# A change to a kernel

A Trainium2 kernel in Tile for eight cores. Each change is traced through the code before it is run; then its result is given, and at the end why.

## The inputs

From the reference program:

~~~python
kernel_name = 'mk_adaln_d1_jaxref_r8_d33931'
~~~

The reference program's inputs, by name, type and shape, before any split over the cores:

~~~text
L0_attn_x: bfloat16 [2, 1024, 256]
L0_attn_weight_qkv: bfloat16 [3072, 256]
L0_attn_weight_proj: bfloat16 [256, 2048]
L0_ffn_SU_ug: bfloat16 [256]
L0_ffn_SU_dp: bfloat16 [1024]
L0_ffn_Wscale_ug: bfloat16 [2048]
L0_ffn_Wscale_dp: bfloat16 [256]
L0_ffn_W_up: bfloat16 [1024, 256]
L0_ffn_W_gate: bfloat16 [1024, 256]
L0_ffn_W_down: bfloat16 [256, 1024]
L0_c: bfloat16 [2, 256]
L0_wmod: bfloat16 [256, 1536]
~~~

## The kernel

This version passes the check below.

~~~python
import contextlib
import numpy as np
import ml_dtypes
import concourse.bass as bass
from concourse import mybir
BF = mybir.dt.bfloat16
F32 = mybir.dt.float32
ALU = mybir.AluOpType
ACTF = mybir.ActivationFunctionType
G8 = [list(range(8))]
SCALE = 1.0 / float(np.sqrt(128.0))
def input_shard_spec():
    all8 = ("core_a", "core_b", "hbm")
    grp = ("core_b", "hbm")
    return {
        "L0_attn_x": ("core_a", None, None),
        "L0_c": ("core_a", None),
        "L0_attn_weight_qkv": (grp, None),
        "L0_attn_weight_proj": (None, grp),
        "L0_ffn_W_up": (all8, None),
        "L0_ffn_W_gate": (all8, None),
        "L0_ffn_W_down": (all8, None),
    }
def _hadamard(n):
    h = np.ones((1, 1), np.float32)
    while h.shape[0] < n:
        h = np.block([[h, h], [h, -h]])
    return h
def _consts():
    had = _hadamard(128)
    k = np.arange(128)
    mask = np.where(k[None, :] >= k[:, None], 3.0e38, 0.0).astype(np.float32)
    sel = np.zeros((128, 4, 128), np.float32)
    for r in range(8):
        for p in range(16):
            for blk in range(4):
                sel[r * 16 + p, blk, (r // 4) * 64 + blk * 16 + p] = 1.0
    return np.concatenate([mask, had, -had, sel.reshape(128, 512)], axis=1).astype(ml_dtypes.bfloat16)
def kernel(tc, ins, outs):
    nc = tc.nc
    out = outs[0]
    iddram = nc.inline_tensor(np.eye(128, dtype=np.float32).astype(ml_dtypes.bfloat16), name="kident")
    cdram = nc.inline_tensor(_consts(), name="kconsts")
    with contextlib.ExitStack() as es:
        cp = es.enter_context(tc.tile_pool(name="const", bufs=1))
        wk = es.enter_context(tc.tile_pool(name="work", bufs=2))
        wo = es.enter_context(tc.tile_pool(name="wo", bufs=3))
        ep = es.enter_context(tc.tile_pool(name="ep", bufs=1))
        pp = es.enter_context(tc.tile_pool(name="pp", bufs=6))
        psS = es.enter_context(tc.psum_pool(name="psS", bufs=2))
        psO = es.enter_context(tc.psum_pool(name="psO", bufs=4))
        psM = es.enter_context(tc.psum_pool(name="psM", bufs=2))
        ms = contextlib.ExitStack()
        ms.enter_context(tc.manual_schedule())
        def mps(name="m", dt=F32, w=512):
            return psM.tile([128, w], dt, name=name, tag="m")
        def sps(name="s", dt=F32, w=512):
            return psS.tile([128, w], dt, name=name, tag="s")
        def ops(name="o", dt=F32, w=258):
            return psO.tile([128, w], dt, name=name, tag="o")
        xt = cp.tile([128, 8, 256], BF, name="xt")
        xr = ins["L0_attn_x"][0].rearrange("(t p) f -> p t f", p=128)
        cc2 = cp.tile([128, 2], BF, name="cc2")
        ident = cp.tile([128, 128], BF, name="ident")
        wm = cp.tile([128, 2, 1536], BF, name="wm")
        wmr = ins["L0_wmod"].rearrange("(t p) f -> p t f", p=128)
        wq = cp.tile([128, 6, 256], BF, name="wq")
        kc = cp.tile([128, 896], BF, name="kc")
        mask = kc[:, 0:128]
        had = kc[:, 128:256]
        nhad = kc[:, 256:384]
        sel = kc[:, 384:896].rearrange("p (b t) -> p b t", b=4)
        rows = cp.tile([14, 128], BF, name="rows")
        wug = cp.tile([128, 2, 256], BF, name="wug")
        wdn = cp.tile([32, 1024], BF, name="wdn")
        wp = cp.tile([128, 2, 512], BF, name="wp")
        nc.sync.dma_start(out=xt[:, 0:2, :], in_=xr[:, 0:2, :])
        nc.sync.dma_start(out=cc2[:], in_=ins["L0_c"][0].rearrange("(t p) -> p t", p=128))
        nc.sync.dma_start(out=xt[:, 2:4, :], in_=xr[:, 2:4, :])
        nc.sync.dma_start(out=ident[:], in_=iddram[:, :])
        nc.sync.dma_start(out=wq[:], in_=ins["L0_attn_weight_qkv"].rearrange("(t p) f -> p t f", p=128))
        nc.sync.dma_start(out=wm[:, :, 0:512], in_=wmr[:, :, 0:512])
        nc.sync.dma_start(out=xt[:, 4:8, :], in_=xr[:, 4:8, :])
        nc.sync.dma_start(out=kc[:], in_=cdram[:, :])
        nc.sync.dma_start(out=wm[:, :, 512:1536], in_=wmr[:, :, 512:1536])
        nc.sync.dma_start(out=rows[0:8, :], in_=ins["L0_ffn_SU_dp"].rearrange("(t f) -> t f", f=128))
        nc.sync.dma_start(out=rows[8:10, :], in_=ins["L0_ffn_SU_ug"].rearrange("(t f) -> t f", f=128))
        nc.sync.dma_start(out=rows[10:12, :], in_=ins["L0_ffn_Wscale_dp"].rearrange("(t f) -> t f", f=128))
        pid = nc.sync.partition_id()
        ws = ins["L0_ffn_Wscale_ug"].rearrange("(u t f) -> u t f", u=2, f=128)
        nc.sync.dma_start(out=rows[12:14, :], in_=ws[:, bass.ds(pid, 1), :].rearrange("u t f -> (u t) f"))
        nc.sync.dma_start(out=wp[:], in_=ins["L0_attn_weight_proj"].rearrange("(t p) f -> p t f", p=128))
        nc.sync.dma_start(out=wug[:, 0, :], in_=ins["L0_ffn_W_up"][:, :])
        nc.sync.dma_start(out=wug[:, 1, :], in_=ins["L0_ffn_W_gate"][:, :])
        nc.sync.dma_start(out=wdn[:], in_=ins["L0_ffn_W_down"][:, :])
        wrm = cp.tile([128, 512], BF, name="wrm")
        nc.vector.memset(wrm[:], 0.0)
        tl = cp.tile([128, 1], F32, name="tl")
        nc.scalar.activation(tl[:], wrm[:, 0:1], ACTF.Tanh)
        vS = cp.tile([128, 8, 130], BF, name="vS")
        nc.vector.memset(vS[:, :, 128:130], 1.0)
        wps = mps("warm")
        def warm(n, w=512):
            for _ in range(n):
                nc.tensor.matmul(wps[:, 0:w], lhsT=wrm[:, 0:128], rhs=wrm[:, 0:w], start=True, stop=True)
        warm(9)
        stats = cp.tile([128, 8, 6], F32, name="stats")
        mv = cp.tile([128, 8, 2], F32, name="mv")
        rstd = cp.tile([128, 8], F32, name="rstd")
        ve = cp.tile([128, 8], F32, name="ve")
        nhalf = cp.tile([128, 8], F32, name="nhalf")
        nc.gpsimd.memset(nhalf[:], -0.5)
        nmr = cp.tile([128, 8], F32, name="nmr")
        xn = cp.tile([128, 8, 256], BF, name="xn")
        hT = cp.tile([128, 2, 1024], BF, name="hT")
        qT = cp.tile([128, 8, 4, 128], BF, name="qT")
        kT = cp.tile([128, 1024], BF, name="kT")
        wqT = cp.tile([128, 2, 768], BF, name="wqT")
        modT = cp.tile([128, 12], F32, name="modT")
        g1a = cp.tile([128, 2], F32, name="g1a")
        def ln_stats(j, n=2):
            for t in range(2 * j, 2 * j + n):
                nc.vector.bn_stats(stats[:, t, :], xt[:, t, :])
            for t in range(2 * j, 2 * j + n):
                nc.vector.bn_aggr(mv[:, t, :], stats[:, t, :])
            s = slice(2 * j, 2 * j + n)
            nc.vector.tensor_scalar(ve[:, s], mv[:, s, 1], 1e-5, None, ALU.add)
            nc.gpsimd.tensor_tensor(rstd[:, s], ve[:, s], nhalf[:, s], ALU.pow)
        def norm_dve(t):
            nc.vector.tensor_scalar(xn[:, t, :], xt[:, t, :], mv[:, t, 0:1], rstd[:, t:t + 1], ALU.subtract, ALU.mult)
        def norm_act(t):
            nc.vector.scalar_tensor_tensor(nmr[:, t:t + 1], mv[:, t, 0:1], -1.0, rstd[:, t:t + 1], ALU.mult, ALU.mult)
            nc.scalar.activation(xn[:, t, :], xt[:, t, :], ACTF.Identity, scale=rstd[:, t:t + 1], bias=nmr[:, t:t + 1])
        def ln_transpose(j):
            p0 = ops("xT", BF, 256)
            p1 = ops("xT", BF, 256)
            for u in range(2):
                for f, ps in ((0, p0), (1, p1)):
                    nc.tensor.transpose(ps[:, u * 128:u * 128 + 128], xn[:, 2 * j + u, f * 128:f * 128 + 128], ident[:])
            nc.scalar.activation(hT[:, 0, j * 256:j * 256 + 256], p0[:], ACTF.Identity, scale=g1a[:, 0:1], bias=modT[:, 0:1])
            nc.vector.tensor_scalar(hT[:, 1, j * 256:j * 256 + 256], p1[:], g1a[:, 1:2], modT[:, 1:2], ALU.mult, ALU.add)
        def k_half(hf):
            tok = slice(hf * 512, hf * 512 + 512)
            ps = ops("k", F32, 512)
            for t in range(2):
                nc.tensor.matmul(ps[:], lhsT=wqT[:, t, 512:640], rhs=hT[:, t, tok], start=(t == 0), stop=(t == 1))
            nc.scalar.copy(kT[:, tok], ps[:])
        def q_half(hf, h):
            tok = slice(hf * 512, hf * 512 + 512)
            ps = ops("q", F32, 512)
            for t in range(2):
                nc.tensor.matmul(ps[:], lhsT=wqT[:, t, h * 128:h * 128 + 128], rhs=hT[:, t, tok], start=(t == 0), stop=(t == 1))
            dst = qT[:, 4 * hf:4 * hf + 4, h, :]
            src = ps[:].rearrange("p (b q) -> p b q", b=4)
            if hf == 0 or h != 3:
                nc.scalar.copy(dst, src)
            else:
                nc.vector.tensor_copy(dst, src)
        def v_half(hf):
            ps = ops("v", F32, 512)
            for m in range(4):
                for t in range(2):
                    nc.tensor.matmul(ps[:, m * 128:m * 128 + 128], lhsT=hT[:, t, hf * 512 + m * 128:hf * 512 + m * 128 + 128], rhs=wqT[:, t, 640:768], start=(t == 0), stop=(t == 1))
            nc.vector.tensor_copy(vS[:, 4 * hf:4 * hf + 4, 0:128], ps[:].rearrange("p (m d) -> p m d", m=4))
        ln_stats(0)
        ch = cp.tile([128, 2], F32, name="ch")
        nc.vector.tensor_scalar(ch[:], cc2[:], 0.5, None, ALU.mult)
        th = cp.tile([128, 2], F32, name="th")
        nc.scalar.activation(th[:], cc2[:], ACTF.Tanh, scale=0.5)
        scT = cp.tile([128, 2], BF, name="scT")
        nc.vector.scalar_tensor_tensor(scT[:], th[:], 1.0, ch[:], ALU.add, ALU.mult)
        ps = mps("mod1")
        ln_stats(1)
        pws = []
        for t in range(2):
            pw = sps("wt", BF, 768)
            for m in range(6):
                nc.tensor.transpose(pw[:, m * 128:m * 128 + 128], wq[:, m, t * 128:t * 128 + 128], ident[:])
            pws.append(pw)
        norm_act(1)
        norm_dve(0)
        nc.scalar.copy(wqT[:, 0, :], pws[0][:])
        for o in range(4):
            for t in range(2):
                nc.tensor.matmul(ps[:, o:o + 1], lhsT=wm[:, t, o * 128:o * 128 + 128], rhs=scT[:, t:t + 1], start=(t == 0), stop=(t == 1))
        norm_dve(2)
        norm_dve(3)
        nc.vector.tensor_scalar(g1a[:], ps[:, 2:4], 1.0, None, ALU.add)
        nc.vector.tensor_copy(modT[:, 0:4], ps[:, 0:4])
        nc.vector.tensor_copy(wqT[:, 1, :], pws[1][:])
        ln_transpose(0)
        warm(1)
        ln_transpose(1)
        warm(1)
        ln_stats(2)
        ln_stats(3)
        for t in range(4, 8):
            norm_dve(t)
        k_half(0)
        q_half(0, 0)
        q_half(0, 1)
        q_half(0, 2)
        q_half(0, 3)
        v_half(0)
        ln_transpose(2)
        ln_transpose(3)
        vec = cp.tile([128, 14], F32, name="vec")
        def t_vec():
            ps = mps("vt", BF, 16)
            nc.tensor.transpose(ps[:, 0:14], rows[:], ident[0:14, 0:14])
            nc.vector.tensor_copy(vec[:], ps[:, 0:14])
        def clamp_gate(dst, src, tmp):
            nc.gpsimd.tensor_scalar(tmp, src, 0.0, 2.0, ALU.is_ge, ALU.mult)
            nc.gpsimd.tensor_scalar(tmp, tmp, -1.0, None, ALU.add)
            nc.gpsimd.tensor_tensor(dst, src, tmp, ALU.mult)
            nc.gpsimd.tensor_scalar(dst, dst, 0.25, None, ALU.max)
            nc.gpsimd.tensor_tensor(dst, dst, tmp, ALU.mult)
        def diag(dst, col):
            nc.gpsimd.tensor_tensor(dst, ident[:], col.broadcast_to([128, 128]), ALU.mult)
        gate = cp.tile([128, 12], F32, name="gate")
        gtmp = cp.tile([128, 12], F32, name="gtmp")
        dga = cp.tile([128, 2, 128], BF, name="dga")
        pay = cp.tile([128, 784], BF, name="pay")
        nc.vector.memset(pay[:, 780:784], 0.0)
        def t_mod():
            ps = mps("mod2")
            for o in range(4, 12):
                for t in range(2):
                    nc.tensor.matmul(ps[:, o:o + 1], lhsT=wm[:, t, o * 128:o * 128 + 128], rhs=scT[:, t:t + 1], start=(t == 0), stop=(t == 1))
            nc.vector.tensor_copy(modT[:, 4:12], ps[:, 4:12])
            clamp_gate(gate[:, 4:12], modT[:, 4:12], gtmp[:, 4:12])
            for t in range(2):
                diag(dga[:, t, :], gate[:, 4 + t:5 + t])
        def t_payx():
            gw = wk.tile([128, 6], F32, name="gw")
            nc.gpsimd.tensor_scalar(gw[:, 0:2], modT[:, 8:10], 1.0, None, ALU.add)
            nc.gpsimd.tensor_copy(gw[:, 2:4], modT[:, 6:8])
            nc.gpsimd.tensor_tensor(gw[:, 4:6], gate[:, 10:12], vec[:, 10:12], ALU.mult)
            nc.gpsimd.tensor_copy(pay[:, 768:774], gw[:])
            nc.gpsimd.tensor_tensor(pay[:, 774:780], gw[:], pay[:, 768:774], ALU.subtract)
        wpT = cp.tile([128, 4, 256], BF, name="wpT")
        def t_wp(pr):
            ps = mps("wpt")
            for h in range(2):
                for t in range(2):
                    nc.tensor.matmul(ps[:, h * 256 + t * 128:h * 256 + t * 128 + 128], lhsT=wp[:, t, (2 * pr + h) * 128:(2 * pr + h) * 128 + 128], rhs=dga[:, t, :], start=True, stop=True)
            nc.scalar.copy(wpT[:, 2 * pr:2 * pr + 2, :], ps[:].rearrange("p (h f) -> p h f", h=2))
        dg = cp.tile([128, 2, 128], BF, name="dg")
        wt1 = cp.tile([128, 2, 256], BF, name="wt1")
        wd1 = cp.tile([128, 256], BF, name="wd1")
        bt = [cp.tile([128, 8, 32], F32, name="bt%d" % s) for s in range(4)]
        wall = cp.tile([128, 8, 784], BF, name="wall")
        def t_dg():
            for u in range(2):
                diag(dg[:, u, :], vec[:, 12 + u:13 + u])
        def t_wt1():
            ps = mps("wt1p")
            for t in range(2):
                for u in range(2):
                    nc.tensor.matmul(ps[:, t * 256 + u * 128:t * 256 + u * 128 + 128], lhsT=wug[:, u, t * 128:t * 128 + 128], rhs=dg[:, u, :], start=True, stop=True)
            nc.scalar.copy(wt1[:], ps[:].rearrange("p (t f) -> p t f", t=2))
        def t_wdt():
            ps = mps("wdt", BF, 256)
            for b in range(8):
                nc.tensor.transpose(ps[:, b * 32:b * 32 + 32], wdn[:, b * 128:b * 128 + 128], ident[0:32, 0:32])
            nc.vector.tensor_copy(wd1[:], ps[:])
        def t_wh():
            ps = mps("wh")
            for a in range(2):
                for t in range(2):
                    nc.tensor.matmul(ps[:, a * 256:a * 256 + 256], lhsT=(nhad if a == 1 and t == 1 else had), rhs=wt1[:, t, :], start=(t == 0), stop=(t == 1))
            for a in range(2):
                nc.vector.tensor_scalar(pay[:, a * 256:a * 256 + 256], ps[:, a * 256:a * 256 + 256], vec[:, 8 + a:9 + a], 1.0 / 16.0, ALU.mult, ALU.mult)
        def t_wdh():
            ps = mps("wdh", F32, 256)
            nc.tensor.matmul(ps[:], lhsT=had, rhs=wd1[:], start=True, stop=True)
            nc.vector.tensor_scalar(bt[0][:].rearrange("p b o -> p (b o)"), ps[:], 1.0 / 32.0, None, ALU.mult)
            for s in range(3):
                src = bt[s][:].rearrange("p (a c d) o -> p c a (d o)", c=2, d=1 << s)
                dst = bt[s + 1][:].rearrange("p (a c d) o -> p c a (d o)", c=2, d=1 << s)
                nc.gpsimd.tensor_tensor(dst[:, 0], src[:, 0], src[:, 1], ALU.add)
                nc.gpsimd.tensor_tensor(dst[:, 1], src[:, 0], src[:, 1], ALU.subtract)
            nc.gpsimd.tensor_tensor(pay[:, 512:768].rearrange("p (b o) -> p b o", b=8), bt[3][:], vec[:, 0:8].unsqueeze(2).broadcast_to([128, 8, 32]), ALU.mult)
        def exch(dst, src, **pat):
            with tc.collective(replica_groups=G8, shared_outs=[dst], sems=1) as cc:
                (recv,) = cc.sems
                inc = cc.remote_dma_broadcast_einops(dst, src, remote_sem=recv, **pat)
                cc.wait_inc(recv, inc, acquire=[dst])
        def t_wgather():
            exch(wall[:], pay[:], repeat="R p f -> S p R f")
        GB = cp.tile([128, 256], F32, name="GB")
        gcol = cp.tile([128, 2, 4, 64], BF, name="gcol")
        mx = cp.tile([128, 2, 4], F32, name="mx")
        def t_gcol():
            nc.vector.tensor_tensor(mx[:], wall[:, 0:8:4, 768:772], wall[:, 0:8:4, 774:778], ALU.add)
            for b in range(2):
                for hl in range(2):
                    nc.gpsimd.tensor_copy(gcol[:, b, 2 * hl:2 * hl + 2], wall[:, 4 * b, 772 + 6 * hl:774 + 6 * hl].unsqueeze(2).broadcast_to([128, 2, 64]))
        def t_GB():
            ps = mps("gb", F32, 256)
            for b in range(2):
                for t in range(2):
                    for hl in range(2):
                        nc.tensor.matmul(ps[64 * b:64 * b + 64, t * 128:t * 128 + 128], lhsT=gcol[:, b, 2 * hl + t, :], rhs=ident[:], start=(hl == 0), stop=(hl == 1))
            nc.scalar.copy(GB[:], ps[:])
        rl = cp.tile([128, 8, 4], F32, name="rl")
        part = [cp.tile([128, 4, 256], BF, name="part%d" % c) for c in range(2)]
        rec = [cp.tile([128, 1024], BF, name="rec%d" % c) for c in range(2)]
        order = [3, 0, 1, 4, 2, 5, 6, 7]
        units = []
        for i in order:
            ks = list(range(i))
            ks.insert((i + 1) // 2, i)
            for n, k in enumerate(ks):
                units.append((i, k, n == 0, n == len(ks) - 1))
        P = {}
        O = {}
        def emit_qk(u):
            i, k, first, last = units[u]
            s = sps()
            nc.tensor.matmul(s[:], lhsT=kT[:, k * 128:k * 128 + 128], rhs=qT[:, i].rearrange("p h q -> p (h q)"), start=True, stop=True)
            p = pp.tile([128, 4, 128], BF, name="p", tag="p")
            nc.scalar.activation(p[:].rearrange("p h q -> p (h q)"), s[:], ACTF.Exp, scale=SCALE)
            if k == i:
                nc.vector.tensor_tensor(p[:], p[:], mask.unsqueeze(1).broadcast_to([128, 4, 128]), ALU.min)
            P[u] = p
        def emit_pv(u):
            i, k, first, last = units[u]
            if first:
                O[i] = [ops(), ops()]
            p = P.pop(u)
            for h in range(4):
                o = O[i][h // 2]
                nc.tensor.matmul(o[:, (h % 2) * 129:(h % 2) * 129 + 129], lhsT=p[:, h, :], rhs=vS[:, k, 0:129], start=(first and h % 2 == 0), stop=(last and h % 2 == 1), skip_group_check=True)
            if last:
                on = wo.tile([128, 4, 128], BF, name="on", tag="on")
                for j in range(2):
                    ov = O[i][j][:].rearrange("p (h d) -> p h d", h=2)
                    nc.vector.reciprocal(rl[:, i, 2 * j:2 * j + 2], ov[:, :, 128])
                    nc.vector.tensor_tensor(on[:, 2 * j:2 * j + 2, :], ov[:, :, 0:128], rl[:, i, 2 * j:2 * j + 2].unsqueeze(2).broadcast_to([128, 2, 128]), ALU.mult)
                return on
        def emit_tr(i, on):
            pt = mps("oT", BF)
            for h in range(4):
                nc.tensor.transpose(pt[:, h * 128:h * 128 + 128], on[:, h, :], ident[:])
            ot = wk.tile([128, 4, 128], BF, name="ot", tag="ot")
            nc.vector.tensor_copy(ot[:].rearrange("p h q -> p (h q)"), pt[:])
            return ot
        def emit_proj(i, ot):
            pj = mps("pj", F32, 256)
            for h in range(4):
                nc.tensor.matmul(pj[:], lhsT=ot[:, h, :], rhs=wpT[:, h, :], start=(h == 0), stop=(h == 3))
            nc.vector.scalar_tensor_tensor(part[i // 4][:, i % 4, :], xt[:, i, :], 0.25, pj[:], ALU.mult, ALU.add)
        def finish_last(i, on):
            ots = []
            for j in range(2):
                pt = mps("oT", BF, 256)
                for h in range(2):
                    nc.tensor.transpose(pt[:, h * 128:h * 128 + 128], on[:, 2 * j + h, :], ident[:])
                ot = wk.tile([128, 2, 128], BF, name="otl", tag="otl")
                (nc.scalar.copy if j == 0 else nc.vector.tensor_copy)(ot[:].rearrange("p h q -> p (h q)"), pt[:])
                ots.append(ot)
            pj = ops("pj", F32, 256)
            for h in range(4):
                nc.tensor.matmul(pj[:], lhsT=ots[h // 2][:, h % 2, :], rhs=wpT[:, h, :], start=(h == 0), stop=(h == 3))
            nc.vector.scalar_tensor_tensor(part[i // 4][:, i % 4, :], xt[:, i, :], 0.25, pj[:], ALU.mult, ALU.add)
        okc = cp.tile([128, 8, 4], F32, name="okc")
        oks = cp.tile([128, 1], F32, name="oks")
        okb = cp.tile([128, 1], BF, name="okb")
        onec = cp.tile([128, 128], BF, name="onec")
        nc.gpsimd.memset(onec[:], 1.0)
        def check_sums():
            nc.vector.tensor_scalar(okc[:], rl[:], 1e-20, None, ALU.is_ge)
            nc.vector.scalar_tensor_tensor(okc[:], rl[:], 1e20, okc[:], ALU.is_le, ALU.mult)
            nc.vector.reduce_sum(oks[:], okc[:].rearrange("p b h -> p (b h)"), axis=mybir.AxisListType.X)
            nc.vector.tensor_copy(okb[:], oks[:])
        badf = cp.tile([128, 1], BF, name="badf")
        def count_bad():
            pc = ops("cnt", F32, 2)
            nc.tensor.matmul(pc[:, 0:1], lhsT=onec[:], rhs=okb[:], start=True, stop=True)
            nc.vector.tensor_scalar(badf[:], pc[:, 0:1], 4095.5, None, ALU.is_lt)
        def put_flag(yo):
            nc.gpsimd.tensor_copy(yo[:, 256:258], badf[:].broadcast_to([128, 2]))
        class Ffn:
            def __init__(self, c):
                self.c = c
            def sel(self):
                px = mps("x1", F32, 256)
                rv = rec[self.c][:].rearrange("p (b f) -> p b f", b=4)
                for b in range(4):
                    nc.tensor.matmul(px[:], lhsT=sel[:, b, :], rhs=rv[:, b, :], start=(b == 0), stop=(b == 3))
                st = wk.tile([128, 6], F32, name="st", tag="st")
                m2 = wk.tile([128, 4], F32, name="m2", tag="m2")
                nc.vector.bn_stats(st[:], px[:])
                nc.vector.bn_aggr(m2[:, 0:2], st[:])
                nc.vector.tensor_scalar(m2[:, 3:4], m2[:, 1:2], 1e-5, None, ALU.add)
                nc.gpsimd.tensor_tensor(m2[:, 2:3], m2[:, 3:4], nhalf[:, 0:1], ALU.pow)
                self.px, self.m2 = px, m2
            def norm(self):
                px, m2 = self.px, self.m2
                self.xn2 = wk.tile([128, 256], BF, name="xn2", tag="xn2")
                nc.vector.tensor_scalar(self.xn2[:], px[:], m2[:, 0:1], m2[:, 2:3], ALU.subtract, ALU.mult)
            def copy_x1(self):
                self.x1 = wk.tile([128, 256], F32, name="x1", tag="x1")
                nc.scalar.copy(self.x1[:], self.px[:])
            def tr(self):
                pts = [mps("x2T", BF, 128), ops("x2T", BF, 128)]
                for t in range(2):
                    nc.tensor.transpose(pts[t][:], self.xn2[:, t * 128:t * 128 + 128], ident[:])
                self.h2 = wk.tile([128, 2, 128], BF, name="h2", tag="h2")
                for t in range(2):
                    for b in range(2):
                        wx = mx[:, b, :]
                        src = pts[t][:, b * 64:b * 64 + 64]
                        dst = self.h2[:, t, b * 64:b * 64 + 64]
                        if t == 0:
                            nc.scalar.activation(dst, src, ACTF.Identity, scale=wx[:, t:t + 1], bias=wx[:, 2 + t:3 + t])
                        else:
                            nc.vector.tensor_scalar(dst, src, wx[:, t:t + 1], wx[:, 2 + t:3 + t], ALU.mult, ALU.add)
                self.copy_x1()
                self.gT = wk.tile([128, 8, 128], BF, name="gT", tag="gT")
            def _ug(self, dst, n, off):
                for r in range(2):
                    for t in range(2):
                        nc.tensor.matmul(dst[:, r * 128:r * 128 + 128], lhsT=wall[:, 2 * n + r, t * 256 + off:t * 256 + off + 128], rhs=self.h2[:, t, :], start=(t == 0), stop=(t == 1))
            def gate_mm(self, n):
                self.pg = sps("pg", F32, 256)
                self._ug(self.pg, n, 128)
            def gate(self, n):
                self.gate_mm(n)
                self.gate_act()
            def gate_act(self):
                self.sg = wo.tile([128, 256], F32, name="sg", tag="sg")
                nc.scalar.activation(self.sg[:], self.pg[:], ACTF.Silu)
            def up(self, n):
                pu = ops("pu", F32, 256)
                self._ug(pu, n, 0)
                nc.vector.tensor_tensor(self.gT[:, 2 * n:2 * n + 2, :].rearrange("p r q -> p (r q)"), self.sg[:], pu[:], ALU.mult)
            def down(self, n):
                if n == 0:
                    self.py = ops("py", F32, 256)
                py = self.py
                for k in (2 * n, 2 * n + 1):
                    nc.tensor.matmul(py[:].rearrange("p (r o) -> p r o", r=8), lhsT=self.gT[:, k, :], rhs=wall[:, :, 512 + k * 32:544 + k * 32], start=(k == 0), stop=(k == 7))
            def fin(self):
                    py = self.py
                    y1 = wk.tile([128, 256], F32, name="y1", tag="y1")
                    nc.vector.tensor_tensor(y1[:], py[:], GB[:], ALU.mult)
                    self.yo = wk.tile([128, 258], BF, name="yo", tag="yo")
                    eng = nc.gpsimd if self.c == 0 else nc.vector
                    eng.tensor_tensor(self.yo[:, 0:256], y1[:], self.x1[:], ALU.add)
            def gather(self, flag=False):
                c = self.c
                w = 258 if flag else 256
                ev = ep.tile([128, 8, w], BF, name="ev%d" % c, tag="ev%d" % c)
                exch(ev[:], self.yo[:, 0:w], repeat="R p f -> S p R f")
                for b in range(2):
                    dst = out[b, c * 512:c * 512 + 512, :].rearrange("(q r) f -> q r f", r=8)
                    nc.sync.dma_start(out=dst, in_=ev[b * 64:b * 64 + 64, :, 0:256])
                return ev
        fa, fb = Ffn(0), Ffn(1)
        nu = len(units)
        todo = {u: [] for u in range(nu + 12)}
        def at(u, f):
            todo[u].append(f)
        at(0, lambda: k_half(1))
        at(0, lambda: q_half(1, 0))
        at(1, t_vec)
        at(1, t_mod)
        at(1, t_dg)
        at(1, lambda: q_half(1, 1))
        at(2, lambda: q_half(1, 2))
        at(3, lambda: q_half(1, 3))
        at(3, lambda: v_half(1))
        at(4, t_wdt)
        at(5, lambda: t_wp(0))
        at(6, lambda: t_wp(1))
        at(7, t_wdh)
        at(9, t_wt1)
        at(10, t_payx)
        at(11, t_wh)
        at(13, t_wgather)
        at(27, t_gcol)
        at(27, fa.sel)
        at(28, fa.norm)
        at(30, t_GB)
        at(31, fa.tr)
        emit_qk(0)
        emit_qk(1)
        for u in range(nu):
            if u + 2 < nu:
                emit_qk(u + 2)
            on = emit_pv(u)
            if on is not None:
                i = units[u][0]
                cell = {}
                def f_tr(i=i, on=on, cell=cell):
                    cell["ot"] = emit_tr(i, on)
                def f_pj(i=i, cell=cell):
                    emit_proj(i, cell["ot"])
                if u < nu - 1:
                    at(u + 3, f_tr)
                    at(u + 6, f_pj)
                    if i == 2:
                        at(u + 6, lambda: exch(rec[0][:], part[0][:].rearrange("p b f -> p (b f)"), rearrange="R (p S) f -> S (R p) f"))
                else:
                    last = (lambda: finish_last(i, on),)
            for f in todo[u]:
                f()
        for u in range(nu, nu + 12):
            for f in todo[u]:
                f()
        fa.gate_mm(0)
        last[0]()
        exch(rec[1][:], part[1][:].rearrange("p b f -> p (b f)"), rearrange="R (p S) f -> S (R p) f")
        fa.gate_act()
        fa.up(0)
        fa.gate(1)
        fa.up(1)
        fa.gate(2)
        fa.up(2)
        fa.gate(3)
        fa.up(3)
        for n in range(4):
            fa.down(n)
        fb.sel()
        fa.fin()
        fb.norm()
        for _ in range(4):
            nc.tensor.matmul(fa.px[:], lhsT=wrm[:, 0:128], rhs=wrm[:, 0:256], start=True, stop=True)
        fb.tr()
        check_sums()
        count_bad()
        put_flag(fa.yo)
        ev = fa.gather(flag=True)
        for n in range(4):
            fb.gate(n)
            fb.up(n)
        for n in range(4):
            fb.down(n)
        fb.fin()
        fb.gather()
        flag = cp.tile([1, 8], mybir.dt.int32, name="flag")
        fsum = cp.tile([1, 8], F32, name="fsum")
        nc.gpsimd.tensor_copy(fsum[:], ev[0:1, :, 256])
        for w in (4, 2, 1):
            nc.gpsimd.tensor_tensor(fsum[:, 0:w], fsum[:, 0:w], fsum[:, w:2 * w], ALU.add)
        nc.gpsimd.tensor_copy(flag[:], fsum[:])
        ms.close()
        sl = es.enter_context(tc.tile_pool(name="slow", bufs=2))
        rv = nc.values_load(flag[0:1, 0:1], min_val=0, max_val=8)
        with tc.If(rv > 0, preferred_fallthrough_block=False):
            mk = sl.tile([128, 128], F32, name="mk", tag="mk")
            pm = mps("mk", BF, 128)
            nc.tensor.transpose(pm[:], mask, ident[:])
            nc.vector.tensor_scalar(mk[:], pm[:], 1.5e38, 2.0, ALU.subtract, ALU.mult)
            for i in range(8):
                n = i + 1
                on = wo.tile([128, 4, 128], BF, name="on", tag="on")
                for h in range(4):
                    sc = sl.tile([128, 1024], F32, name="sc", tag="sc")
                    for k0 in range(0, n, 4):
                        w = min(4, n - k0) * 128
                        ps = sps("ss")
                        nc.tensor.matmul(ps[:, 0:w], lhsT=qT[:, i, h, :], rhs=kT[:, k0 * 128:k0 * 128 + w], start=True, stop=True)
                        nc.scalar.copy(sc[:, k0 * 128:k0 * 128 + w], ps[:, 0:w])
                    nc.vector.tensor_tensor(sc[:, i * 128:n * 128], sc[:, i * 128:n * 128], mk[:], ALU.min)
                    rm = sl.tile([128, 2], F32, name="rm", tag="rm")
                    nc.vector.reduce_max(rm[:, 0:1], sc[:, 0:n * 128], axis=mybir.AxisListType.X)
                    nc.vector.tensor_scalar(rm[:, 1:2], rm[:, 0:1], -SCALE, None, ALU.mult)
                    pe = sl.tile([128, 1024], BF, name="pe", tag="pe")
                    nc.scalar.activation(pe[:, 0:n * 128], sc[:, 0:n * 128], ACTF.Exp, scale=SCALE, bias=rm[:, 1:2])
                    pt = sps("pt", BF, 1024)
                    for k in range(n):
                        nc.tensor.transpose(pt[:, k * 128:k * 128 + 128], pe[:, k * 128:k * 128 + 128], ident[:])
                    pq = sl.tile([128, 1024], BF, name="pq", tag="pq")
                    nc.vector.tensor_copy(pq[:, 0:n * 128], pt[:, 0:n * 128])
                    o = ops("os", F32, 129)
                    for k in range(n):
                        nc.tensor.matmul(o[:], lhsT=pq[:, k * 128:k * 128 + 128], rhs=vS[:, k, 0:129], start=(k == 0), stop=(k == n - 1))
                    rs = sl.tile([128, 1], F32, name="rs", tag="rs")
                    nc.vector.reciprocal(rs[:], o[:, 128:129])
                    nc.vector.tensor_scalar(on[:, h, :], o[:, 0:128], rs[:], None, ALU.mult)
                emit_proj(i, emit_tr(i, on))
            for c in range(2):
                exch(rec[c][:], part[c][:].rearrange("p b f -> p (b f)"), rearrange="R (p S) f -> S (R p) f")
            for f in (Ffn(0), Ffn(1)):
                f.sel()
                f.norm()
                f.tr()
                for n in range(4):
                    f.gate(n)
                    f.up(n)
                for n in range(4):
                    f.down(n)
                f.fin()
                f.gather()
~~~

## The check

Each version is built for the chip and then run in the instruction-level simulator with its race detector on. The run must end, and the outputs must be finite and agree with the reference within bounds. A version can fail by a data race, a semaphore race, a deadlock, NaN or inf, wrong values, a read of memory that it has not written, or a refusal by the build. The simulator fills memory that was never written with NaN and refuses most reads of bytes that still belong to an earlier tile. Tile gives a tile its slot at its first write; tiles of one tag take their slots in the order in which the code first writes them, while other ready work may be reordered; a deadlock over slots is found when the kernel is built.

## Change 1, to the kernel above

~~~diff
--- before.py
+++ after.py
@@ -202,8 +202,6 @@
         q_half(0, 2)
         q_half(0, 3)
         v_half(0)
-        ln_transpose(2)
-        ln_transpose(3)
         vec = cp.tile([128, 14], F32, name="vec")
         def t_vec():
             ps = mps("vt", BF, 16)
@@ -354,7 +352,7 @@
         def finish_last(i, on):
             ots = []
             for j in range(2):
-                pt = mps("oT", BF, 256)
+                pt = (mps if j == 0 else ops)("oT", BF, 256)
                 for h in range(2):
                     nc.tensor.transpose(pt[:, h * 128:h * 128 + 128], on[:, 2 * j + h, :], ident[:])
                 ot = wk.tile([128, 2, 128], BF, name="otl", tag="otl")
@@ -439,6 +437,7 @@
             def down(self, n):
                 if n == 0:
                     self.py = ops("py", F32, 256)
+                    self.yo = wk.tile([128, 258], BF, name="yo", tag="yo")
                 py = self.py
                 for k in (2 * n, 2 * n + 1):
                     nc.tensor.matmul(py[:].rearrange("p (r o) -> p r o", r=8), lhsT=self.gT[:, k, :], rhs=wall[:, :, 512 + k * 32:544 + k * 32], start=(k == 0), stop=(k == 7))
@@ -446,7 +445,6 @@
                     py = self.py
                     y1 = wk.tile([128, 256], F32, name="y1", tag="y1")
                     nc.vector.tensor_tensor(y1[:], py[:], GB[:], ALU.mult)
-                    self.yo = wk.tile([128, 258], BF, name="yo", tag="yo")
                     eng = nc.gpsimd if self.c == 0 else nc.vector
                     eng.tensor_tensor(self.yo[:, 0:256], y1[:], self.x1[:], ALU.add)
             def gather(self, flag=False):
@@ -487,6 +485,8 @@
         at(31, fa.tr)
         emit_qk(0)
         emit_qk(1)
+        ln_transpose(2)
+        ln_transpose(3)
         for u in range(nu):
             if u + 2 < nu:
                 emit_qk(u + 2)
@@ -521,25 +521,29 @@
         fa.up(2)
         fa.gate(3)
         fa.up(3)
+        check_sums()
         for n in range(4):
             fa.down(n)
         fb.sel()
+        count_bad()
         fa.fin()
         fb.norm()
-        for _ in range(4):
-            nc.tensor.matmul(fa.px[:], lhsT=wrm[:, 0:128], rhs=wrm[:, 0:256], start=True, stop=True)
+        kt = ops("keep", F32, 256)
+        def keep(n):
+            for _ in range(n):
+                nc.tensor.matmul(kt[:], lhsT=wrm[:, 0:128], rhs=wrm[:, 0:256], start=True, stop=True)
+        keep(14)
         fb.tr()
-        check_sums()
-        count_bad()
-        put_flag(fa.yo)
-        ev = fa.gather(flag=True)
+        keep(5)
+        fa.gather()
         for n in range(4):
             fb.gate(n)
             fb.up(n)
         for n in range(4):
             fb.down(n)
+        put_flag(fb.yo)
         fb.fin()
-        fb.gather()
+        ev = fb.gather(flag=True)
         flag = cp.tile([1, 8], mybir.dt.int32, name="flag")
         fsum = cp.tile([1, 8], F32, name="fsum")
         nc.gpsimd.tensor_copy(fsum[:], ev[0:1, :, 256])
~~~

### Trace

1. The diff, hunk by hunk.
   - `ln_transpose(2)` and `ln_transpose(3)` move from after `v_half(0)` to after `emit_qk(1)`. They touch tag "o" (psO, 4 slots), `xn`, and `hT[:, :, 512:1024]`.
   - `finish_last`: the j=1 `pt` moves from tag "m" (psM, 2 slots) to tag "o".
   - `down(0)` now calls `wk.tile(... tag="yo")`, and `fin` no longer does.
   - `check_sums()` moves before the `fa.down` loop, and `count_bad()` moves between `fb.sel()` and `fa.fin()`.
   - The four dummy matmuls into `fa.px` become `keep(14)` and `keep(5)` into a new psO tile `kt`.
   - The flag moves from `fa.yo` to `fb.yo`. `fa.gather()` now has w=256, `fb.gather(flag=True)` has w=258, and `ev` is now fb's tile.

2. Moved transposes: what runs ahead of them? `order` starts with i=3, where `ks=[0,1,2]` gets 3 inserted at index 2, giving [0,1,3,2]. `emit_qk(0)` reads `kT[:, 0:128]` and `qT[:, 3]`; `emit_qk(1)` reads `kT[:, 128:256]` and `qT[:, 3]`. `k_half(0)` and `q_half(0, 0..3)` write these, all earlier in the code. Neither needs the second half of `hT`.

3. Who reads `hT[:, :, 512:1024]` first? `at(0, lambda: k_half(1))` does, inside the loop at u=0, after both moved calls. The writes are still ahead of the read.

4. Does the psO sequence change? The tile order was q0..q3, v, four xT, then O[3]'s pair at `emit_pv(0)`. The `emit_qk` calls use only psS, so the psO sequence is the same. In psS the two "wt" tiles are drained by the copies into `wqT`, which are already emitted; s0 and s1 take those slots. `emit_qk(2)` needs s0 released by its Exp, which ACT has ahead of the four xT drains. ACT now runs exp0, exp1, then the hT writes; the Exps depend only on s0 and s1. There is no loop.

5. `finish_last`. The j=0 tile in "m" is drained by `nc.scalar.copy`, the j=1 tile in "o" by `nc.vector.tensor_copy`. The units number 36, so the last is u=35. psO then holds O[7]'s two tiles, already read by the reciprocal and multiply in `emit_pv(35)`. O[6]'s pair was read when block 6 ended, and `fa.tr`'s x2T at u=31. So slots become free for `pt` and then `pj` without needing any later instruction. A 128 x 256 bf16 tile is 512 bytes, inside one 2 KiB bank. PE output to PSUM and a VectorE read are both legal.

6. psM after losing the late `fa.px` write. Before, `fa.px` held one of two slots from u=27 until the dummy matmuls. Now its last access is `copy_x1` in `fa.tr` at u=31, so the slot frees earlier. `fb.sel`'s px and `fb.tr`'s x2T can take the two slots. Pressure on "m" falls.

7. psO from `fa.up(0)` on: pu0, pu1, pu2, pu3, py, cnt, kt, x2T, then fb's pu0. When cnt is first written, py occupies one slot, and the pu tiles are released by the `tensor_tensor` instructions that write `gT`. Then py, cnt, kt and x2T occupy four different slots. Does `keep(5)` after `fb.tr` hold kt too long? fb's pu0 comes after `keep(5)` and can take py's slot, released by `fa.fin`'s `y1` multiply, or cnt's slot, released by the `badf` compare. Neither release depends on fb's pu0. Four slots are enough.

8. Do the DVE and PE queues cross? PE: fa's ups, the downs, `fb.sel`, cnt matmul, 14 keeps, `fb.tr` transposes. DVE: fa's `gT` writes, `check_sums`, fb's bn_stats, `badf` compare, `fa.fin`, `fb.norm`. `fa.down` needs `gT`, which is ahead of `check_sums` on DVE. The cnt matmul needs `okb` from `check_sums`, which waits only on `rl`. The `badf` compare needs cnt, which PE issues after `fb.sel`. The transposes need `xn2` from `fb.norm`, which needs the Pool pow emitted in `fb.sel`. Every wait points backwards.

9. Is `rl` complete when `check_sums` moves up? Each `rl[:, i, 2j:2j+2]` is written in `emit_pv` at a last unit; the final one, i=7, is at u=35, before `fa.gate_mm(0)`. All 32 columns are written. 128 x 32 = 4096 against the 4095.5 threshold is unchanged.

10. `kt` has no reader. Its matmuls each use `start=True`, with `wrm` zeroed by the memset. Does an unread bank matter? The Trainium skill says `first_mm` clears the bits of the whole bank in the quadrants it touches, so a second open group in that bank would be hurt; kt has a slot of its own and py is in another. The next user of that bank is a pu tile whose first matmul has `start=(t == 0)`. The two r columns run one after the other, each group finishing first, so clearing bits loses no sum.

11. `yo`. The slot is taken at first write. fa's is in `fa.fin`, Pool writing columns 0:256. fb's is now `put_flag(fb.yo)`, Pool writing 256:258, after `fb.down(0)` has created the name. `self.yo` therefore exists there; creation in `fin` would have been too late. `fb.fin` then writes 0:256 on DVE: bytes 0..511 against 512..515, disjoint. Tag "yo" has two slots, one each, first written fa then fb.

12. Are all sent bytes written? `fa.gather()` sends `yo[:, 0:256]`, all from `fin`; the unwritten 256:258 of `fa.yo` are not sent. `fb.gather(flag=True)` sends 258 columns: 256 from `fin`, 2 from `put_flag`. `badf` is written by `count_bad` earlier and Tile orders Pool behind DVE.

13. The flag read: `ev[0:1, :, 256]` now indexes fb's [128, 8, 258] tile, filled by the collective and acquired through `acquire=[dst]`. Index 256 is inside it. Each core receives all eight flags, so all take the same branch. ev0 shrinks from 4128 to 4096 bytes and ev1 grows the same 32, so space is level.

14. The slow path. `f.down(0)` creates `yo`, `f.fin` writes 0:256, and `f.gather()` sends 256. Its 256-wide ev1 fits the 258-wide slot. The `fsum` copy, one of ev1's readers, precedes the branch, so reuse has a recorded reader to wait for. The collectives keep their count and order.

15. Weighing. No fault was found. The riskiest new access is `kt`, kept alive across `fb.tr` with psO filled by py, cnt, kt and x2T; it closes because `fa.fin` and the `badf` compare are emitted before fb's first pu. Next is the Pool write into `fb.yo` before `fb.fin`, closed by the `self.yo` line in `down`. The forecast is a pass.

Verdict before the run: it passes the check (chance of passing: 90 in 100).

### Result

The version passed the check.

## Why change 1 passed

A near version deadlocked:

~~~text
concourse.bass_interp.DeadlockException: Deadlock detected!
Tile x2T_1060 (needed by I-1062, InstMatmult from kernel.py::407) is waiting for a slot of tag 'm' of pool 'psM' (bufs=2); all of that tag's slots are held by x1_1027, x1_829.
If the tiles on a line above must be live at the same time, raise bufs= for their tag or give some of them another tag.
Core 0, ins I-1063, InstMatmult from kernel.py::407 deadlocked waiting for instruction I-1062, InstMatmult from kernel.py::407 to start in instruction I-1063
Core 0, ins I-1065, InstActivation from kernel.py::415 deadlocked waiting for instruction I-1062, InstMatmult from kernel.py::407 to complete in instruction I-1065
[cut]
~~~

From that version to this one:

~~~diff
--- before.py
+++ after.py
@@ -529,7 +529,8 @@
         fa.fin()
         fb.norm()
+        kt = ops("keep", F32, 256)
         def keep(n):
             for _ in range(n):
-                nc.tensor.matmul(fa.px[:], lhsT=wrm[:, 0:128], rhs=wrm[:, 0:256], start=True, stop=True)
+                nc.tensor.matmul(kt[:], lhsT=wrm[:, 0:128], rhs=wrm[:, 0:256], start=True, stop=True)
         keep(14)
         fb.tr()
~~~

The place that could break is tag "m" of `psM`, with two slots. `fb.sel` takes one for `self.px`, and that tile stays live until `copy_x1`, which `fb.tr` emits after its transposes. The first x2T of `fb.tr`, from `mps("x2T", BF, 128)`, therefore needs the other slot, so `fa.px` must be finished by then.

The near version's `keep(n)` wrote `fa.px[:]`, and `keep(5)` stands after `fb.tr()`. So `fa.px` could not be released before matmuls that come later than the transposes needing its slot. The message prints this: x2T_1060 waits for tag 'm' while x1_1027 and x1_829 hold both slots. From the emission order, x1_829 is likely `fa.px` and x1_1027 likely `fb.px`.

Here `kt = ops("keep", F32, 256)` sends the filler matmuls to `psO`, and the last access to `fa.px` is `copy_x1` in `fa.tr`. In `psO` the four slots suffice: `fa.fin` and the `badf` compare release py and cnt without waiting for fb's pu tiles.

The passing kernel before the change also wrote `fa.px` late, but all four of those matmuls stood before `fb.tr()`.

The rule, that a tile keeps its slot until its last access, rests on the code and the message.

On a chip. No chip run of this version is shown, and a pass in the simulator leaves that open.

The trace in hindsight. Step 4 is loose in one place: it sets all four xT drains behind the Exps on ACT, while `ln_transpose` drains `p1` with `nc.vector.tensor_scalar`, so only two of the four are on ACT; its result stands. Step 6 decided the case: with the late `fa.px` matmuls gone, the slot frees after `fa.tr`, and `fb.sel`'s px and `fb.tr`'s x2T fit the two slots of "m". Step 7 closed the cost of moving the filler to `psO`: py, cnt, kt and x2T make four tiles for four slots. Step 15 named `kt` in `psO` as the riskiest access, while the near run shows the sharper edge was "m", which step 6 had already closed. The pass settles, for the simulator, the doubts about slot order, the unread `kt` bank and the flag moved to `fb.yo`. The recounts hold: 36 units, 4096 sums, 4128 and 4096 bytes. The slow path of step 14 is read from code only; no printed run shows whether it was entered.

To carry over. When filler matmuls are added on both sides of a step that needs a new PSUM tile, check which tile they write: a later write keeps that tile's slot, and where `tc.manual_schedule()` fixes PE's written order and every slot of the tag is held by tiles whose last access must come after the step, the step in between can never start.
